# Zero-filling of the routed-row table in DRAM: two fills in flight on two semaphores, an earlier start, and unrolled SP loops

A Trainium2 kernel in raw Bass, reviewed for correctness before it was run.

## The reference

~~~python
import numpy as np
import jax
import jax.numpy as jnp
def _softmax(x, axis=-1):
    return jax.nn.softmax(x, axis=axis)
def _gelu(x):
    return jax.nn.gelu(x, approximate=True)
def _silu(x):
    return jax.nn.silu(x)
def _sigmoid(x):
    return jax.nn.sigmoid(x)
def _layernorm(x, axis=-1, eps=1e-05):
    m = jnp.mean(x, axis=axis, keepdims=True)
    v = jnp.var(x, axis=axis, keepdims=True)
    return (x - m) / jnp.sqrt(v + eps)
def _scatter_add(tgt, idx, src, axis=0):
    return tgt.at[idx].add(src)
def _segment_sum(src, seg, n):
    return jax.ops.segment_sum(src, seg, n)
kernel_name = 'mk_lm_tower_d1_tok_ids512_r4_b3e938'
def setup_inputs(seed: int=0):
    np.random.seed(seed)
    _w = jnp.asarray
    def _rec_inputs():
        import jax
        import jax.numpy as jnp
        _rk = jax.random.key(seed)
        x = jax.random.randint(jax.random.fold_in(_rk, 1), (32, 96), 0, 31983, jnp.int32)
        return x
    x = _rec_inputs()
    def _L0_tok_setup():
        import jax, jax.numpy as jnp
        import numpy as np
        D_MODEL = 128
        D_FF = 512
        VOCAB = 8000
        B, N = (2, 96)
        EPS = 1e-06
        def positional_encoding(n, d):
            pos = np.arange(n)[:, None].astype(np.float64)
            i = np.arange(d)[None, :]
            ang = pos / np.power(10000.0, 2 * (i // 2) / np.float32(d))
            ang[:, 0::2] = np.sin(ang[:, 0::2])
            ang[:, 1::2] = np.cos(ang[:, 1::2])
            return jnp.asarray(ang, dtype=jnp.float32)
        def layer_norm(x, gamma, beta):
            mu = jnp.mean(x, axis=-1, keepdims=True)
            var = jnp.mean(jnp.square(x - mu), axis=-1, keepdims=True)
            return (x - mu) / jnp.sqrt(var + EPS) * gamma + beta
        key = jax.random.key(seed)
        ks = jax.random.split(key, 12)
        s = 0.02
        return {'tokens': jax.random.randint(ks[0], (B, N), 0, VOCAB, dtype=jnp.int32), 'emb': jax.random.normal(ks[1], (VOCAB, D_MODEL), jnp.float32) * s, 'Wq': jax.random.normal(ks[2], (D_MODEL, D_MODEL), jnp.float32) * s, 'bq': jnp.zeros((D_MODEL,), jnp.float32), 'Wk': jax.random.normal(ks[3], (D_MODEL, D_MODEL), jnp.float32) * s, 'bk': jnp.zeros((D_MODEL,), jnp.float32), 'Wv': jax.random.normal(ks[4], (D_MODEL, D_MODEL), jnp.float32) * s, 'bv': jnp.zeros((D_MODEL,), jnp.float32), 'attn_scale': jax.random.normal(ks[5], (D_MODEL,), jnp.float32) * 0.05, 'Wo': jax.random.normal(ks[6], (D_MODEL, D_MODEL), jnp.float32) * s, 'bo': jnp.zeros((D_MODEL,), jnp.float32), 'g1': jnp.ones((D_MODEL,), jnp.float32), 'beta1': jnp.zeros((D_MODEL,), jnp.float32), 'W1': jax.random.normal(ks[7], (D_MODEL, D_FF), jnp.float32) * s, 'bf1': jnp.zeros((D_FF,), jnp.float32), 'W2': jax.random.normal(ks[8], (D_FF, D_MODEL), jnp.float32) * s, 'bf2': jnp.zeros((D_MODEL,), jnp.float32), 'g2': jnp.ones((D_MODEL,), jnp.float32), 'beta2': jnp.zeros((D_MODEL,), jnp.float32)}
    _L0_tok_all = _L0_tok_setup()
    _L0_tok_in = {k: v for k, v in _L0_tok_all.items() if k in ('emb', 'Wq', 'bq', 'Wk', 'bk', 'Wv', 'bv', 'attn_scale', 'Wo', 'bo', 'g1', 'beta1', 'W1', 'bf1', 'W2', 'bf2', 'g2', 'beta2')}
    del _L0_tok_all
    def _L0_attn_setup():
        import jax, jax.numpy as jnp
        import numpy as np
        B, T, K, H = (8, 256, 128, 8)
        key = jax.random.key(seed)
        kx, kq, kk, kv, ko = jax.random.split(key, 5)
        s = 0.02
        return {'x': jax.random.normal(kx, (B, T, K), dtype=jnp.float32), 'Wq': jax.random.normal(kq, (K * H, K), dtype=jnp.float32) * s, 'Wk': jax.random.normal(kk, (K * H, K), dtype=jnp.float32) * s, 'Wv': jax.random.normal(kv, (K * H, K), dtype=jnp.float32) * s, 'Wo': jax.random.normal(ko, (K, K * H), dtype=jnp.float32) * s}
    _L0_attn_all = _L0_attn_setup()
    _L0_attn_in = {k: v for k, v in _L0_attn_all.items() if k in ('Wq', 'Wk', 'Wv', 'Wo')}
    del _L0_attn_all
    def _L0_ffn_setup():
        import jax, jax.numpy as jnp
        import numpy as np
        D, E, DR, K, DFF, DSH = (128, 64, 64, 2, 512, 256)
        TEMP = 0.7
        SHARED_SCALE = 0.25
        EPS = 1e-05
        def _ln(x, g, b):
            m = jnp.mean(x, axis=-1, keepdims=True)
            v = jnp.mean(jnp.square(x - m), axis=-1, keepdims=True)
            return (x - m) * jax.lax.rsqrt(v + EPS) * g + b
        key = jax.random.key(seed)
        ks = jax.random.split(key, 16)
        s = 0.02
        return {'x': jax.random.normal(ks[0], (1, 128, D), dtype=jnp.float32), 'ln1_g': jnp.ones((D,), jnp.float32), 'ln1_b': jnp.zeros((D,), jnp.float32), 'Wr': jax.random.normal(ks[1], (D, DR), jnp.float32) * s, 'codebook': jax.random.normal(ks[2], (E, DR), jnp.float32), 'W1': jax.random.normal(ks[3], (E, D, DFF), jnp.float32) * s, 'b1': jnp.zeros((E, DFF), jnp.float32), 'W2': jax.random.normal(ks[4], (E, DFF, D), jnp.float32) * s, 'b2': jnp.zeros((E, D), jnp.float32), 'Ws1': jax.random.normal(ks[5], (D, DSH), jnp.float32) * s, 'bs1': jnp.zeros((DSH,), jnp.float32), 'Ws2': jax.random.normal(ks[6], (DSH, D), jnp.float32) * s, 'bs2': jnp.zeros((D,), jnp.float32), 'ffln_g': jnp.ones((D,), jnp.float32), 'ffln_b': jnp.zeros((D,), jnp.float32), 'Wf1': jax.random.normal(ks[7], (D, DFF), jnp.float32) * s, 'bf1': jnp.zeros((DFF,), jnp.float32), 'Wf2': jax.random.normal(ks[8], (DFF, D), jnp.float32) * s, 'bf2': jnp.zeros((D,), jnp.float32)}
    _L0_ffn_all = _L0_ffn_setup()
    _L0_ffn_in = {k: v for k, v in _L0_ffn_all.items() if k in ('ln1_g', 'ln1_b', 'Wr', 'codebook', 'W1', 'b1', 'W2', 'b2', 'Ws1', 'bs1', 'Ws2', 'bs2', 'ffln_g', 'ffln_b', 'Wf1', 'bf1', 'Wf2', 'bf2')}
    del _L0_ffn_all
    return {'x': x, 'L0_tok_emb': _L0_tok_in['emb'], 'L0_tok_Wq': _L0_tok_in['Wq'], 'L0_tok_bq': _L0_tok_in['bq'], 'L0_tok_Wk': _L0_tok_in['Wk'], 'L0_tok_bk': _L0_tok_in['bk'], 'L0_tok_Wv': _L0_tok_in['Wv'], 'L0_tok_bv': _L0_tok_in['bv'], 'L0_tok_attn_scale': _L0_tok_in['attn_scale'], 'L0_tok_Wo': _L0_tok_in['Wo'], 'L0_tok_bo': _L0_tok_in['bo'], 'L0_tok_g1': _L0_tok_in['g1'], 'L0_tok_beta1': _L0_tok_in['beta1'], 'L0_tok_W1': _L0_tok_in['W1'], 'L0_tok_bf1': _L0_tok_in['bf1'], 'L0_tok_W2': _L0_tok_in['W2'], 'L0_tok_bf2': _L0_tok_in['bf2'], 'L0_tok_g2': _L0_tok_in['g2'], 'L0_tok_beta2': _L0_tok_in['beta2'], 'L0_attn_Wq': _L0_attn_in['Wq'], 'L0_attn_Wk': _L0_attn_in['Wk'], 'L0_attn_Wv': _L0_attn_in['Wv'], 'L0_attn_Wo': _L0_attn_in['Wo'], 'L0_ffn_ln1_g': _L0_ffn_in['ln1_g'], 'L0_ffn_ln1_b': _L0_ffn_in['ln1_b'], 'L0_ffn_Wr': _L0_ffn_in['Wr'], 'L0_ffn_codebook': _L0_ffn_in['codebook'], 'L0_ffn_W1': _L0_ffn_in['W1'], 'L0_ffn_b1': _L0_ffn_in['b1'], 'L0_ffn_W2': _L0_ffn_in['W2'], 'L0_ffn_b2': _L0_ffn_in['b2'], 'L0_ffn_Ws1': _L0_ffn_in['Ws1'], 'L0_ffn_bs1': _L0_ffn_in['bs1'], 'L0_ffn_Ws2': _L0_ffn_in['Ws2'], 'L0_ffn_bs2': _L0_ffn_in['bs2'], 'L0_ffn_ffln_g': _L0_ffn_in['ffln_g'], 'L0_ffn_ffln_b': _L0_ffn_in['ffln_b'], 'L0_ffn_Wf1': _L0_ffn_in['Wf1'], 'L0_ffn_bf1': _L0_ffn_in['bf1'], 'L0_ffn_Wf2': _L0_ffn_in['Wf2'], 'L0_ffn_bf2': _L0_ffn_in['bf2']}
def reference(x, L0_tok_emb, L0_tok_Wq, L0_tok_bq, L0_tok_Wk, L0_tok_bk, L0_tok_Wv, L0_tok_bv, L0_tok_attn_scale, L0_tok_Wo, L0_tok_bo, L0_tok_g1, L0_tok_beta1, L0_tok_W1, L0_tok_bf1, L0_tok_W2, L0_tok_bf2, L0_tok_g2, L0_tok_beta2, L0_attn_Wq, L0_attn_Wk, L0_attn_Wv, L0_attn_Wo, L0_ffn_ln1_g, L0_ffn_ln1_b, L0_ffn_Wr, L0_ffn_codebook, L0_ffn_W1, L0_ffn_b1, L0_ffn_W2, L0_ffn_b2, L0_ffn_Ws1, L0_ffn_bs1, L0_ffn_Ws2, L0_ffn_bs2, L0_ffn_ffln_g, L0_ffn_ffln_b, L0_ffn_Wf1, L0_ffn_bf1, L0_ffn_Wf2, L0_ffn_bf2):
    import jax
    import jax.numpy as jnp
    def _L0_tok_ref(tokens, emb, Wq, bq, Wk, bk, Wv, bv, attn_scale, Wo, bo, g1, beta1, W1, bf1, W2, bf2, g2, beta2):
        import jax, jax.numpy as jnp
        import numpy as np
        D_MODEL = 128
        D_FF = 512
        VOCAB = 8000
        B, N = (2, 96)
        EPS = 1e-06
        def positional_encoding(n, d):
            pos = np.arange(n)[:, None].astype(np.float64)
            i = np.arange(d)[None, :]
            ang = pos / np.power(10000.0, 2 * (i // 2) / np.float32(d))
            ang[:, 0::2] = np.sin(ang[:, 0::2])
            ang[:, 1::2] = np.cos(ang[:, 1::2])
            return jnp.asarray(ang, dtype=jnp.float32)
        def layer_norm(x, gamma, beta):
            mu = jnp.mean(x, axis=-1, keepdims=True)
            var = jnp.mean(jnp.square(x - mu), axis=-1, keepdims=True)
            return (x - mu) / jnp.sqrt(var + EPS) * gamma + beta
        x = emb[tokens] * jnp.sqrt(jnp.float32(D_MODEL))
        x = x + positional_encoding(N, D_MODEL)[None, :, :]
        q = x @ Wq + bq
        k = x @ Wk + bk
        v = x @ Wv + bv
        scores = jnp.einsum('d,bijd->bij', attn_scale, jnp.tanh(q[:, :, None, :] + k[:, None, :, :]))
        weights = jax.nn.softmax(scores, axis=-1)
        attn = jnp.einsum('bij,bjd->bid', weights, v)
        attn = attn @ Wo + bo
        x = layer_norm(x + attn, g1, beta1)
        h = jax.nn.relu(x @ W1 + bf1)
        y = h @ W2 + bf2
        return layer_norm(x + y, g2, beta2)
    def _L0_attn_ref(x, Wq, Wk, Wv, Wo):
        import jax, jax.numpy as jnp
        import numpy as np
        B, T, K, H = (8, 256, 128, 8)
        b, t, k = x.shape
        h = H
        scale = k ** 0.25
        def proj(W):
            return (x @ W.T).reshape(b, t, h, k).transpose(0, 2, 1, 3)
        q = proj(Wq) / scale
        kk_ = proj(Wk) / scale
        v = proj(Wv)
        dot = jnp.einsum('bhtd,bhsd->bhts', q, kk_)
        causal = jnp.tril(jnp.ones((t, t), dtype=bool))
        dot = jnp.where(causal[None, None], dot, -jnp.inf)
        attn = jax.nn.softmax(dot, axis=-1)
        out = jnp.einsum('bhts,bhsd->bhtd', attn, v)
        out = out.transpose(0, 2, 1, 3).reshape(b, t, h * k)
        return out @ Wo.T
    def _L0_ffn_ref(x, ln1_g, ln1_b, Wr, codebook, W1, b1, W2, b2, Ws1, bs1, Ws2, bs2, ffln_g, ffln_b, Wf1, bf1, Wf2, bf2):
        import jax, jax.numpy as jnp
        import numpy as np
        D, E, DR, K, DFF, DSH = (128, 64, 64, 2, 512, 256)
        TEMP = 0.7
        SHARED_SCALE = 0.25
        EPS = 1e-05
        def _ln(x, g, b):
            m = jnp.mean(x, axis=-1, keepdims=True)
            v = jnp.mean(jnp.square(x - m), axis=-1, keepdims=True)
            return (x - m) * jax.lax.rsqrt(v + EPS) * g + b
        B, S, _ = x.shape
        T = B * S
        h = _ln(x, ln1_g, ln1_b).reshape(T, D)
        r = h @ Wr
        logits = r @ codebook.T / TEMP
        probs = jax.nn.softmax(logits, axis=-1)
        vals, idx = jax.lax.top_k(probs, K)
        w = vals / jnp.sum(vals, axis=-1, keepdims=True)
        combine = jnp.zeros((T, E), x.dtype).at[jnp.arange(T)[:, None], idx].set(w)
        eh = jax.nn.silu(jnp.einsum('td,edf->tef', h, W1) + b1)
        eo = jnp.einsum('tef,efd->ted', eh, W2) + b2
        moe = jnp.einsum('te,ted->td', combine, eo)
        shared = (jax.nn.silu(h @ Ws1 + bs1) @ Ws2 + bs2) * SHARED_SCALE
        hmoe = (moe + shared).reshape(B, S, D)
        f = _ln(hmoe, ffln_g, ffln_b)
        f = jax.nn.silu(f @ Wf1 + bf1) @ Wf2 + bf2
        return x + hmoe + f
    h = _L0_tok_ref(x, L0_tok_emb, L0_tok_Wq, L0_tok_bq, L0_tok_Wk, L0_tok_bk, L0_tok_Wv, L0_tok_bv, L0_tok_attn_scale, L0_tok_Wo, L0_tok_bo, L0_tok_g1, L0_tok_beta1, L0_tok_W1, L0_tok_bf1, L0_tok_W2, L0_tok_bf2, L0_tok_g2, L0_tok_beta2)
    h = h + _L0_attn_ref(_layernorm(h, axis=-1), L0_attn_Wq, L0_attn_Wk, L0_attn_Wv, L0_attn_Wo)
    h = h + _L0_ffn_ref(_layernorm(h, axis=-1), L0_ffn_ln1_g, L0_ffn_ln1_b, L0_ffn_Wr, L0_ffn_codebook, L0_ffn_W1, L0_ffn_b1, L0_ffn_W2, L0_ffn_b2, L0_ffn_Ws1, L0_ffn_bs1, L0_ffn_Ws2, L0_ffn_bs2, L0_ffn_ffln_g, L0_ffn_ffln_b, L0_ffn_Wf1, L0_ffn_bf1, L0_ffn_Wf2, L0_ffn_bf2)
    return h
_drawn_inputs = setup_inputs
def setup_inputs(seed=0):
    import zlib
    import numpy as np
    out = dict(_drawn_inputs(seed))
    spreads = {'L0_tok_bq': (0.0, 2.0),
     'L0_tok_bk': (0.0, 2.0),
     'L0_tok_bv': (0.0, 0.1),
     'L0_tok_bo': (0.0, 0.1),
     'L0_tok_g1': (1.0, 0.2),
     'L0_tok_beta1': (0.0, 0.1),
     'L0_tok_bf1': (0.0, 0.293),
     'L0_tok_bf2': (0.0, 0.1),
     'L0_tok_g2': (1.0, 0.2),
     'L0_tok_beta2': (0.0, 0.1),
     'L0_ffn_ln1_g': (1.0, 0.557),
     'L0_ffn_ln1_b': (0.0, 0.561),
     'L0_ffn_b1': (0.0, 0.784),
     'L0_ffn_b2': (0.0, 0.1),
     'L0_ffn_bs1': (0.0, 0.8),
     'L0_ffn_bs2': (0.0, 0.609),
     'L0_ffn_ffln_g': (1.0, 0.6),
     'L0_ffn_ffln_b': (0.0, 2.0),
     'L0_ffn_bf1': (0.0, 0.662),
     'L0_ffn_bf2': (0.0, 0.1)}
    factors = {'L0_tok_Wq': 198.462,
     'L0_tok_Wk': 37.719,
     'L0_tok_attn_scale': 37.6,
     'L0_attn_Wq': 8.0,
     'L0_attn_Wk': 8.0,
     'L0_ffn_Ws1': 8.0,
     'L0_ffn_Ws2': 8.0}
    for name, (base, spread) in spreads.items():
        noise = np.random.default_rng([zlib.crc32(name.encode()), seed]).standard_normal(out[name].shape)
        drawn = base * np.exp(spread * noise) if base else spread * noise
        out[name] = jnp.asarray(drawn.astype(out[name].dtype))
    for name, factor in factors.items():
        out[name] = (out[name] * factor).astype(out[name].dtype)
    return out
~~~

## The kernel before

This version passed the check below.

Parts that the change does not touch are left out, as marked.

~~~python
from contextlib import ExitStack
import concourse.bass as bass
import numpy as np
from concourse import mybir
F32 = mybir.dt.float32
BF16 = mybir.dt.bfloat16
I32 = mybir.dt.int32
U32 = mybir.dt.uint32
ACT = mybir.ActivationFunctionType
ALU = mybir.AluOpType
AX = mybir.AxisListType
B, N, D = 32, 96, 128
G = 2
PAIRS = B // G
TN = G * N
T = B * N
VOCAB, DFF, H = 8000, 512, 8
FC = DFF // D
E, DR, TOPK, DSH = 64, 64, 2, 256
SC2 = DSH // D
TILE = 128
SLOTS = 16
ROWS_AHEAD = 8
BLOCK = 8
FIXED = 49
LEAST = 3
MOST = -(-((T * TOPK - E) // TILE + E - FIXED) // BLOCK)
MAXT = FIXED + MOST * BLOCK
RESULT_SEMS = 8
SINGLE = 4
ROWS4, TILES3 = 4, 3
NT = T // TILE
NB = NT // G
NBT = G * TILE
RELAY = BLOCK + 1
PAGES = E * T // TILE
FILLS = PAIRS
FILLS_AHEAD = 4
HALF = T // FILLS // 2
DC = D + 1
NO_ID = 8192
SHARED_LATE = 4
RESIDUALS = 3
ROWS_FIRST = 1
QG = 4
SPLIT = 2
QM = N // (QG * SPLIT)
CQ = 3
CPB = QM // CQ
CH = G * CPB
CW = SPLIT * QG * CQ * N
TRING = 4
EARLY = 2
VC = D + 2
EPS_TOK, EPS = 1e-6, 1e-5
SCALE = 1.0 / float(D) ** 0.5
TEMP = 0.7
SHARED = 0.25
MASKED = 2.0 ** 100
WCOLS = 2 * DFF + FC + D
ROWS = ["bo", "g2", "beta2", "bs2", "fbf2"]
FIRST, PAST = -1, PAIRS + 6
SHARED_EARLY = 3
BIG_ORDER = [
# ... lines 65 to 69 left out
T_ORDER = [
    (2, "p1_turn"), (5, "tn_turn"), (3, "xa_turn"), (0, "xs_turn"), (2, "x1_turn"),
]
YA_ORDER = [
# ... lines 74 to 96 left out
BIG_USE, T_USE, YA_USE = (numbered(order) for order in (BIG_ORDER, T_ORDER, YA_ORDER))
for j in range(SHARED_EARLY, NB - SHARED_LATE):
    BIG_USE[f"shared {j}", PAIRS - 1] = len(BIG_USE)
def program(nc, io, out):
    with ExitStack() as ctx:
        def sb(name, shape, dt=F32):
            return ctx.enter_context(nc.sbuf_tensor(name, shape, dt))
        def ps(name):
            return ctx.enter_context(nc.psum_tensor(name, [128, 512], F32))
        rows_dram = nc.dram_tensor("rows_dram", ((PAGES + 1) * TILE, DC), F32).ap()
        x_dram = nc.dram_tensor("x_dram", (T, D), F32).ap()
        eo_dram = nc.dram_tensor("eo_dram", (TOPK * T, D), F32).ap()
# ... lines 109 to 226 left out
        ui = sb("ui", [MAXT, 1], I32)
        tinfo = sb("tinfo", [MAXT, 4])
        ttab = sb("ttab", [1, 2 * MAXT + 2], I32)
        toff = sb("toff", [TILE, ROWS_AHEAD], I32)
        hbT = sb("hbT", [D, 2, TILE])
        act_h = sb("act_h", [D, 2, DFF])
        zeros = act_h[:, :, :].rearrange("p a n -> p (a n)")
        ring = [arena[:, i * CW:(i + 1) * CW] for i in range(TRING)]
        er = arena[:, 0:NT * TOPK * D].rearrange("p (a j d) -> p a j d", a=NB, j=G * TOPK)
# ... lines 236 to 241 left out
        fn = gT_cols[:, 8 * D:10 * D].rearrange("p (g d) -> p g d", g=G)
        fstat = sb("fstat", [128, G, 6])
        fmv = sb("fmv", [128, G, 2])
        fve = sb("fve", [128, G])
        frstd = sb("frstd", [128, G])
        b_s, b_qk, b_o, b_t, b_y = ps("b_s"), ps("b_qk"), ps("b_o"), ps("b_t"), ps("b_y")
        big = [ps("big0"), ps("big1"), ps("big2")]
        p_score = b_s[:, 0:SPLIT * N].rearrange("p (s n) -> p s n", s=SPLIT)
        p_q = b_qk[:, 0:TN]
        p_k = b_qk[:, TN:2 * TN]
        p_vp = b_y[0:N, 0:G * D].rearrange("p (g n) -> p g n", g=G)
        p_rT = b_y[0:DR, 0:TN]
        p_lg = b_y[0:N, 288:288 + G * E].rearrange("p (g e) -> p g e", g=G)
        p_att = b_y[0:N, 0:G * VC].rearrange("p (g n) -> p g n", g=G)
        p_y = b_y[0:N, 0:G * D].rearrange("p (g n) -> p g n", g=G)
        p_ranks = b_y[0:N, 320:320 + G * E]
        p_rank = p_ranks.rearrange("p (g n) -> p g n", g=G)
        p_o = b_o[0:N, 0:G * D].rearrange("p (g n) -> p g n", g=G)
        s = {n: ctx.enter_context(nc.semaphore("s_" + n)) for n in [
            "ids", "ld_a", "ld_b", "late", "consts", "gate", "pool_c", "setup_mm", "setup",
            "raw_mm", "raw_ev", "emb0", "emb1", "emb2", "xs", "kept", "xs_t", "qk", "queries", "add", "tanh", "score",
            "nmax", "exp1", "p1t", "vp", "att", "x1h", "x1_t", "x1T", "f", "y2",
            "h0_rows", "xa", "xa_t", "hg", "hv", "s2", "rs2", "pn",
            "nmax2", "halved", "t2", "o_init", "att2", "res", "tn", "tn_t", "r", "lg",
            "hot", "ohs", "cum", "oh", "rank_ps", "slot", "tid", "scat", "gap_e", "chain",
            "big0_ev", "big1_ev", "big2_ev", "t_ev", "ya_ev",
            *[f"{m}_{n}" for m in ("var", "rstd") for n in ("x1", "x2", "h0", "h1")],
            "x_st", "relaid", "gaps_t", "ysh", "cnt", "tinfo", "trow", "ttab", "zeros", "filled", "x_back", "toff",
            *[f"w{i}" for i in range(SLOTS)], *[f"{n}{r}" for n in ("h", "st") for r in range(ROWS_AHEAD)],
            "tr", "hbT", "g1", "silu", "g2", "eo",
            *[f"er{i}" for i in range(RESULT_SEMS)], "sh_ps", "sh", "ys", "fve", "frstd", "fn", "fT_ps",
            "fT", "f1", "fa", "f2", "of", "out"]}
        s_w = [s[f"w{i}"] for i in range(SLOTS)]
        s_h, s_st = ([s[f"{n}{r}"] for r in range(ROWS_AHEAD)] for n in ("h", "st"))
        s_big = [s["big0_ev"], s["big1_ev"], s["big2_ev"]]
        block = ctx.enter_context(nc.Block())
        def gate(eng, sem, value):
            eng.wait_ge(sem, value)
            eng.sem_inc(s["gate"], 1)
        def bank(p, what):
            return big[BIG_USE[what, p] % 3]
        def bank_free(p, what):
            use = BIG_USE[what, p]
            return s_big[use % 3], use // 3
        def big_read(p, what):
            use = BIG_USE[what, p]
            return s_big[use % 3], use // 3 + 1
        def shared_bank(j):
            return bank(PAIRS - 1, f"shared {j}") if j < NB - SHARED_LATE else big[j % 2]
        def blocks_less(eng, n):
            at = MAXT + n
            return eng.value_load(ttab[0:1, at:at + 1], min_val=LEAST - n, max_val=MOST - n)
        def number(t):
            return t if known(t) else t[0] * BLOCK + (FIXED + t[1])
        def of_ring(t, size):
            return (t if known(t) else FIXED + t[1]) % size
        def uses(t, size):
            if known(t):
                return t // size + 1
            r = FIXED + t[1]
            return t[0] + len(range(r % size, FIXED, size)) + 1
        def later(t, n):
            return t + n if t + n < FIXED else (0, t + n - FIXED)
        def result_sem(j):
            return j if j < SINGLE else SINGLE + (j - SINGLE) // 2
        def next_tile(t):
            if known(t):
                return t + 1 if t + 1 < FIXED else (0, 0)
            return (t[0], t[1] + 1) if t[1] + 1 < BLOCK else (t[0] + 1, 0)
        def tile_less(t, n):
            if known(t):
                return t - n
            if t[1] >= n:
                return (t[0], t[1] - n)
            return (t[0] - 1, t[1] - n + BLOCK) if not known(t[0]) or t[0] > 0 else FIXED + t[1] - n
        def load_rows(eng, t):
            r = of_ring(t, ROWS_AHEAD)
            page = eng.value_load(ttab[0:1, bass.ds(number(t) + (MAXT + 2), 1)], min_val=0, max_val=PAGES)
            eng.dma_start(hrow[r], rows_dram.rearrange("(t p) c -> t p c", p=TILE)[bass.ds(page, 1), :, :]
                         .rearrange("a p c -> (a p) c")).then_inc(s_h[r], 16)
# ... lines 322 to 326 left out
        def _(sp):
            def load(dst, src, sem):
                sp.dma_start(dst, src).then_inc(sem, 16)
            load(tok_i[:, :], io["x"], s["ids"])
            load(ident[:, :], io["ident"], s["ld_a"])
            load(pe_rows[:, :], io["pe"], s["ld_a"])
            load(wqk[:, 0, :], io["L0_tok_Wq"], s["ld_a"])
            load(wqk[:, 1, :], io["L0_tok_Wk"], s["ld_a"])
            load(cols[:, :], io["cols"], s["ld_a"])
            sp.wait_ge(s["emb0"], 16 * G)
            load(wvT[:, :], io["tok_WvT"], s["ld_b"])
            load(wo[:, :], io["L0_tok_Wo"], s["ld_b"])
            for n in ROWS:
                load(rows[n][:, :], io["row_" + n].partition_broadcast(128), s["ld_b"])
            for i, n in enumerate(["Wq", "Wk", "Wv", "WoT"]):
                load(raw[:, i, :].rearrange("p (h d) -> p h d", h=H),
                     io["attn_" + n].rearrange("(h k) d -> k h d", h=H), s["late"])
            load(w1[:, :], io["L0_tok_W1"], s["late"])
            load(w2[:, :, :], io["L0_tok_W2"].rearrange("(c p) n -> p c n", p=D), s["late"])
            load(mask[:, :], io["mask"], s["late"])
            load(wr[:, :], io["L0_ffn_Wr"], s["late"])
            load(cbT[:, :], io["cbT"], s["late"])
            load(tri[:, :], io["tri"], s["late"])
            load(shift_eye[:, :], io["shift_eye"], s["late"])
            load(ws1[:, :], io["L0_ffn_Ws1"], s["late"])
            load(ws2[:, :, :], io["L0_ffn_Ws2"].rearrange("(c p) n -> p c n", p=D), s["late"])
            load(wf1[:, :], io["L0_ffn_Wf1"], s["late"])
            load(wf2[:, :, :], io["L0_ffn_Wf2"].rearrange("(c p) n -> p c n", p=D), s["late"])
            sp.wait_ge(s["zeros"], 1)
            def fill(f, before=None):
                if before is not None:
                    gate(sp, s["filled"], before)
                parts = rows_dram[0:PAGES * TILE, :].rearrange("(e q r) c -> q e (r c)", e=E, r=HALF)
                for h in range(2):
                    sp.dma_start(
                        parts[bass.ds(f * 2 + h, 1), :, :].rearrange("q e (a n) -> (q e) a n", a=FILLS),
                        zeros[h * E:(h + 1) * E, 0:HALF * DC // FILLS].unsqueeze(1)
                        .to_broadcast([E, FILLS, HALF * DC // FILLS])).then_inc(s["filled"], 16)
            def store_x(p):
                gate(sp, s["res"], p + 1)
                sp.dma_start(x_dram[bass.ds(p * TN, TN), :].rearrange("(g n) d -> n g d", g=G),
                             pair_of(res, p)).then_inc(s["x_st"], 16)
            sp.wait_ge(s["ya_ev"], YA_USE["attend1", 0] + 1)
            sp.dma_start(rows_dram[PAGES * TILE:, :], zeros[:, 0:DC]).then_inc(s["filled"], 16)
            for f in range(FILLS_AHEAD):
                fill(f, 32 * f + 16)
            store_x(0)
            with sp.Fori(1, FILLS - FILLS_AHEAD + 1) as p:
                store_x(p)
                fill(p + (FILLS_AHEAD - 1), 32 * (p + (FILLS_AHEAD - 1)) + 16)
            with sp.Fori(FILLS - FILLS_AHEAD + 1, PAIRS) as p:
                store_x(p)
            sp.wait_ge(s["ttab"], 1)
            def load_expert(t):
                slot = of_ring(t, SLOTS)
                e = sp.value_load(ttab[0:1, bass.ds(number(t), 1)], min_val=0, max_val=E - 1)
                sp.dma_start(wslot[:, slot, :], io["wpack"][bass.ds(e, 1), :, :]).then_inc(s_w[slot], 16)
            def next_expert(t):
                if known(t):
                    sp.wait_ge(s["eo"], t + 1)
                else:
                    gate(sp, s["eo"], number(t) + 1)
                load_expert(later(t, SLOTS) if known(t) else (t[0] + 1, t[1]))
            for t in range(ROWS_FIRST):
                load_expert(t)
            sp.wait_ge(s["scat"], 16 * TOPK * B)
            load_rows(sp, 0)
            for t in range(1, ROWS_AHEAD):
                load_rows(sp, t)
                load_expert(t + ROWS_FIRST - 1)
            for t in range(ROWS_AHEAD + ROWS_FIRST - 1, SLOTS):
                load_expert(t)
            for t in range(FIXED):
                if t == BLOCK:
                    sp.wait_ge(s["x_st"], 16 * PAIRS)
                    load(xr.rearrange("p j (g d) -> p (j g) d", g=G), x_dram.rearrange("(q r) d -> r q d", r=TILE),
                         s["x_back"])
                if t + SLOTS < FIXED + BLOCK:
                    next_expert(t)
            blocks = blocks_less(sp, 0)
            with sp.Fori(0, blocks - 1) as v:
                for r in range(BLOCK):
                    next_expert((v, r))
            for r in range(ROWS_AHEAD):
                gate(sp, s_st[of_ring((0, r), ROWS_AHEAD)], (blocks + (uses((0, r), ROWS_AHEAD) - 1)) * 16)
            def load_results(first, past):
                load(er[:, first:past, :, :].rearrange("p a (g k) d -> p (a g) (k d)", k=TOPK),
# ... lines 414 to 419 left out
            def store_out(p):
                gate(sp, s["of"], p + 1)
                sp.dma_start(out.rearrange("b n d -> (b n) d")[bass.ds(p * NBT, NBT), :]
                             .rearrange("(g r) d -> r g d", g=G), of[:, :, :]).then_inc(s["out"], 16)
            store_out(0)
            with sp.Fori(1, NB) as p:
                store_out(p)
            sp.wait_ge(s["out"], 16 * NB)
        @block.gpsimd
        def _(pool):
# ... lines 430 to 450 left out
            pool.iota(iota_t[:, :], [[1, 1]], base=0, channel_multiplier=1,
                      allow_small_or_imprecise_dtypes=True).then_inc(s["pool_c"], 1)
            pool.memset(zeros, 0.0).then_inc(s["zeros"], 1)
            def setup(p):
                if p:
                    return
                pool.wait_ge(s["late"], 16 * 15)
                pool.tensor_copy(ident_h[:, :], ident[0:N, 0:N])
                pool.tensor_copy(mask_h[:, :], mask[:, :]).then_inc(s["halved"], 1)
            def keep_x(p):
                if p == 0:
                    pool.wait_ge(s["setup"], 1)
                pool.wait_ge(s["xs"], p + 1)
                pool.tensor_tensor(pair_of(res, p), xs[:, :, :], v_bias[:, :].unsqueeze(1).to_broadcast([N, G, D]),
                                   ALU.add).then_inc(s["kept"], 1)
            def gather_emb(p, g):
                if p < EARLY:
                    return
                if g == 0:
                    wait(pool, s["xs"], p if p > EARLY else 0)
                b = p * G + g
                gather_rows(emb[:, g, :], eidx[:, b:b + 1], s["emb2"])
# ... lines 473 to 479 left out
            def normalise(p, k):
                pool.wait_ge(s["rs2"], 4 * p + k + 1)
                v = pr[:, 4 * k:4 * k + 4, :]
                pool.tensor_tensor(v, v, rs2[:, 4 * k:4 * k + 4].unsqueeze(2).to_broadcast([N, 4, N]),
                                   ALU.mult).then_inc(s["pn"], 1)
            def residual(p):
                pool.wait_ge(s["tn"], p + 1)
                for g in range(G):
                    last = pool.tensor_scalar(pair_of(res, p)[:, g, :], tn[:, g, :], grow[:, g:g + 1],
                                              mv["h1"][:, g, 0:1], ALU.mult, ALU.add)
                last.then_inc(s["res"], 1)
            def cum_pair(p):
                pool.wait_ge(s["rank_ps"], p + 1)
                pool.tensor_tensor(cums[:, 0, :], cums[:, 1, :], ohs[:, 1, :], ALU.add).then_inc(s["cum"], 1)
            def both_hot(p):
                wait(pool, s["cum"], p)
                pool.wait_ge(s["hot"], p + 1)
                pool.tensor_tensor(ohs[:, :, :], oh[:, :, 0, :], oh[:, :, 1, :], ALU.add).then_inc(s["ohs"], 1)
            def counted(p):
                pool.wait_ge(s["ohs"], p + 1)
                pool.tensor_tensor(cums[:, 1, :], cums[:, 0, :], ohs[:, 0, :], ALU.add).then_inc(s["oh"], 1)
            def keep_rows(p):
                wait(pool, s["scat"], p * 16 * G * TOPK)
                pool.wait_ge(s["tn"], p + 1)
                pool.tensor_copy(rows_now[:, :, 0:D].rearrange("p (g k) d -> p g k d", g=G),
                                 tn[:, :, :].unsqueeze(2).to_broadcast([N, G, TOPK, D]))
                pool.tensor_copy(rows_now[:, :, D], of_pair(choice, p)).then_inc(s["tid"], 1)
            def scatter_rows(p, g):
                if g == 0:
                    pool.wait_ge(s["tid"], p + 1)
                    pool.wait_ge(s["filled"], 32 * p + 48)
                    pool.wait_ge(s["slot"], p + 1)
                for k in range(TOPK):
                    j = g * TOPK + k
                    at_col = p * G * TOPK + j
                    pool.indirect_dma_start(
                        rows_dram, bass.IndirectOffsetOnAxis(ap=slots[:, at_col:at_col + 1].bitcast(U32), axis=0),
                        rows_now[:, j, :], None, bounds_check=E * T - 1,
                        oob_is_err=False).then_inc(s["scat"], 16)
            def body(n):
                at(n, 0, keep_x)
                at(n, -1, gather_emb, 0)
                at(n, 4, normalise, 3)
                at(n, 2, root, "x1")
                at(n, 5, both_hot)
                at(n, 5, counted)
                at(n, -1, gather_emb, 1)
                at(n, 5, keep_rows)
                at(n, 3, normalise, 0)
                at(n, 4, roots_h1)
                at(n, 5, scatter_rows, 0)
                at(n, 5, cum_pair)
                at(n, 4, residual)
                at(n, 2, setup)
                at(n, 2, root, "x2")
                at(n, 3, normalise, 1)
                at(n, 2, root, "h0")
                at(n, 3, normalise, 2)
                at(n, 5, scatter_rows, 1)
            in_turns(body)
            def store_rows(t):
                if known(t):
                    pool.wait_ge(s["eo"], t + 1)
                else:
                    gate(pool, s["eo"], number(t) + 1)
                r = of_ring(t, ROWS_AHEAD)
                pool.indirect_dma_start(
                    eo_dram, bass.IndirectOffsetOnAxis(ap=toff[:, r:r + 1].bitcast(U32), axis=0),
                    eo[r], None, bounds_check=TOPK * T - 1, oob_is_err=False).then_inc(s_st[r], 16)
            def weigh():
                pool.wait_ge(s["gaps_t"], 1)
                pool.tensor_tensor(gap_e[:, :], base_e[:, :], gaps_t[:, :], ALU.pow).then_inc(s["gap_e"], 1)
            for t in range(FIXED):
                store_rows(t)
# ... lines 554 to 565 left out
        def _(act):
# ... lines 567 to 596 left out
            def products(p):
                if p:
                    return
                for i in range(4):
                    act.wait_ge(s["raw_mm"], i + 1)
                    act.activation((mh if i < 2 else vo)[:, (i % 2) * 512:(i % 2 + 1) * 512],
                                   [big[0], big[1], big[2], b_o][i][:, :], ACT.Identity,
                                   scale=-SCALE if i < 2 else 1.0).then_inc(s["raw_ev"], 1)
            def xaT_copy(p):
                wait(act, s["hv"], 4 * p)
# ... lines 607 to 622 left out
                wait(act, s["t2"], 4 * p - 3 + k)
                act.wait_ge(s["nmax2"], 4 * p + k + 1)
                for j in range(4):
                    h = 4 * k + j
                    last = act.activation(pr[:, h, :], bank(p, f"scores {k}")[0:N, j * N:(j + 1) * N], ACT.Exp,
                                          bias=mx2[:, h:h + 1], scale=-1.0, accum_out=es2[:, h:h + 1])
                last.then_inc(big_read(p, f"scores {k}")[0], 1)
            def prT_copy(p, k):
                wait(act, s["att2"], 4 * p - 3 + k)
                act.wait_ge(s["t2"], 4 * p + k + 1)
                act.activation(prT[:, 4 * k:4 * k + 4, :].rearrange("p a n -> p (a n)"),
                               bank(p, f"pr_turn {k}")[0:N, 0:4 * N], ACT.Identity)\
                    .then_inc(big_read(p, f"pr_turn {k}")[0], 1)
            def hT_affine(p):
                act.wait_ge(s["tn_t"], p + 1)
                act.activation(hall[:, p, :], b_t[:, 0:TN],
                               ACT.Identity, bias=ln1_b, scale=ln1_g).then_inc(s["t_ev"], 1)
            def v_copy(p):
                wait(act, s["att"], p)
                act.wait_ge(s["vp"], p + 1)
                act.activation(vrow[:, :, 0:D], p_vp, ACT.Identity).then_inc(s["ya_ev"], 1)
            def rT_copy(p):
                wait(act, s["lg"], p)
                act.wait_ge(s["r"], p + 1)
                act.activation(rT[:, :], p_rT, ACT.Identity).then_inc(s["ya_ev"], 1)
            def silu_shared(j):
                if j == 0:
                    act.wait_ge(s["filled"], 16 + 32 * FILLS)
                    act.preload_act_table(ACT.Silu)
                if j >= 2:
                    act.wait_ge(s["ys"], j - 1)
                act.wait_ge(s["sh_ps"], j + 1)
                for c in range(SC2):
                    last = act.activation(sh[:, j % 2, c, :], shared_bank(j)[:, c * NBT:(c + 1) * NBT], ACT.Silu,
                                          bias=bs1[:, c:c + 1])
                last.then_inc(big_read(PAIRS - 1, f"shared {j}")[0] if j < NB - SHARED_LATE else s["sh"], 1)
            def body(n):
                at(n, 1, tanh, 1)
                at(n, 4, vv_copy, 1)
                at(n, 1, tanh, 2)
                at(n, 4, exp2, 1)
                at(n, 4, vv_copy, 2)
                at(n, 1, tanh, 3)
                at(n, 5, hT_affine)
                at(n, 4, exp2, 2)
                at(n, 4, vv_copy, 3)
                at(n, 5, rT_copy)
                at(n, 4, exp2, 3)
                at(n, 3, xaT_copy)
                at(n, 4, prT_copy, 0)
                at(n, 4, prT_copy, 1)
                at(n, 1, tanh, 4)
                at(n, 3, g_copy, 0)
                at(n, 3, g_copy, 1)
                at(n, 4, prT_copy, 2)
# ... lines 678 to 697 left out
            def next_rows(t):
                if known(t):
                    act.wait_ge(s["toff"], t + 1)
                else:
                    gate(act, s["toff"], number(t) + 1)
# ... lines 703 to 745 left out
        def _(dve):
# ... lines 747 to 773 left out
            def queries(p):
                wait(dve, s["add"], p * CH)
                dve.wait_ge(s["qk"], p + 1)
                dve.tensor_scalar(qT[:, :], p_q, bqk[:, :], None, ALU.add).then_inc(s["queries"], 1)
            def add(p, c):
                if c == 0:
# ... lines 780 to 823 left out
            def means(p, n):
                if n == "h1":
                    wait(dve, s["res"], p)
                ch.wait_for("stat_" + n)
                for g in range(G):
# ... lines 829 to 846 left out
            def x1_rows(p):
                dve.wait_ge(s["kept"], p + 1)
                ch.wait_for("rsum")
                for g in range(G):
                    last = dve.scalar_tensor_tensor(x1[:, g, :], p_att[:, g, 0:D], rsum[:, g:g + 1],
                                                    pair_of(res, p)[:, g, :], ALU.mult, ALU.add)
                last.then_inc(s["ya_ev"], 1)
            def x1_stats(p):
                dve.wait_ge(s["ya_ev"], YA_USE["attend1", p] + 1)
                stats("x1", x1)
            def x1_norm(p):
# ... lines 858 to 866 left out
            def x2_rows(p):
                ch.wait_for("mv_x2")
                for g in range(G):
                    last = dve.scalar_tensor_tensor(xg[:, g, :], p_y[:, g, :], mv["x2"][:, g, 0:1],
                                                    row["g2"][:, :], ALU.subtract, ALU.mult)
                last.then_inc(s["ya_ev"], 1)
            def x2_norm(p):
                wait(dve, s["o_init"], p)
                dve.wait_ge(s["ya_ev"], YA_USE["ffn2", p] + 1)
                dve.wait_ge(s["rstd_x2"], p + 1)
                for g in range(G):
# ... lines 878 to 910 left out
            def route(p):
# ... lines 912 to 916 left out
                for g in range(G):
                    last = dve.max_index(topi[:, g, :], top[:, g, :], p_lg[:, g, :])
                last.then_inc(s["ya_ev"], 1)
                dve.tensor_tensor(gaps[:, p * G:(p + 1) * G], top[:, :, 1], top[:, :, 0], ALU.subtract)
            def chosen(p):
                dve.wait_ge(s["ya_ev"], YA_USE["logits", p] + 1)
                ch.link(dve.tensor_copy(of_pair(topf, p).rearrange("p (g k) -> p g k", g=G), topi[:, :, 0:TOPK]))
                ch.mark("topf")
# ... lines 925 to 931 left out
            def ranks(p):
                dve.wait_ge(s["rank_ps"], p + 1)
                for g in range(G):
                    for k in range(TOPK):
                        j = g * TOPK + k
                        last = dve.tensor_tensor_reduce(rjunk[:, j, :], p_rank[:, g, :], oh[:, g, k, :], 1.0, 0.0,
                                                        ALU.mult, ALU.add, rank[:, j:j + 1])
                last.then_inc(s["ya_ev"], 1)
                dve.wait_ge(s["ya_ev"], YA_USE["ranks", p] + 1)
                ch.link(dve.scalar_tensor_tensor(of_pair(slotf, p), of_pair(topf, p), float(T), rank[:, :],
                                                 ALU.mult, ALU.add))
                ch.wait()
                dve.tensor_scalar(of_pair(slots, p), of_pair(slotf, p), 1.0, None, ALU.mult).then_inc(s["slot"], 1)
            def shared_rows(j):
                dve.wait_ge(s["ys"], j + 1)
                dve.scalar_tensor_tensor(ysh[:, j, :].rearrange("p (g d) -> p g d", g=G),
                                         [b_s, b_qk][j % 2][:, 0:NBT].rearrange("p (g d) -> p g d", g=G), SHARED,
                                         bs2q[:, :].unsqueeze(1).to_broadcast([128, G, D]), ALU.mult, ALU.add)\
                    .then_inc(s["ysh"], 1)
            def body(n):
                at(n, 4, mask_max, 2)
# ... lines 953 to 997 left out
            in_turns(body)
            dve.wait_ge(s["cnt"], 1)
            ch.link(dve.tensor_scalar(cnti[:, :], b_t[0:MAXT, 0:E], float(TILE - 1), None, ALU.add))
            ch.wait()
# ... lines 1002 to 1033 left out
            for n in range(2):
                last = dve.tensor_scalar(tinfo[:, 1 + n:2 + n], tcol[:, 6:7], float(LEAST), float(n),
                                         ALU.max, ALU.subtract)
            last.then_inc(s["tinfo"], 1)
            dve.wait_ge(s["trow"], 1)
            dve.tensor_copy(ttab[0:1, :], b_y[0:1, 0:2 * MAXT + 2]).then_inc(s["ttab"], 1)
            dve.wait_ge(s["ttab"], 1)
            for j in range(2, NB - SHARED_LATE):
                shared_rows(j)
            def hb_affine(t):
# ... lines 1044 to 1049 left out
                dve.tensor_scalar(toff[:, r:r + 1], hrow[r][:, D:DC], float(NO_ID), None, ALU.add)\
                    .then_inc(s["toff"], 1)
            def eo_copy(t):
                dve.wait_ge(s["g2"], number(t) + 1)
# ... lines 1054 to 1056 left out
            def take_relaid():
                dve.wait_ge(s["relaid"], 1)
                dve.tensor_copy(gaps_t[:, :].rearrange("p (m a) -> p a m", a=TILES3),
                                b_y[:, NT * TOPK:NT * (TOPK + 1)].rearrange("p (a m) -> p a m", a=TILES3))\
                    .then_inc(s["gaps_t"], 1)
            def weights(i):
                if i == 0:
# ... lines 1064 to 1071 left out
            def add_fbf2(i):
                if i == 0:
                    dve.wait_ge(s["x_back"], 16)
                for j in range(3 * i, 3 * i + 3):
                    v = xr[:, j, :].rearrange("p (g d) -> p g d", g=G)
# ... lines 1077 to 1100 left out
            def mixture(j):
# ... lines 1102 to 1115 left out
                ch.wait()
                dve.tensor_scalar(fve[:, :], fmv[:, :, 1], EPS, None, ALU.add).then_inc(s["fve"], 1)
                ch.link(dve.tensor_tensor(rh[j % RESIDUALS], hm[:, :, :], xr[:, j, :].rearrange("p (g d) -> p g d", g=G),
                                          ALU.add))
# ... lines 1120 to 1144 left out
        def _(pe):
# ... lines 1146 to 1186 left out
            def v_rows(p):
                if p == 0:
                    pe.wait_ge(s["setup"], 1)
                wait(pe, s["ya_ev"], YA_USE["v_rows", p])
                pe.wait_ge(s["t_ev"], T_USE["xs_turn", p] + 1)
                for g in range(G):
                    last = pe.matmul(p_vp[:, g, :], xT[:, g * N:(g + 1) * N], wvo[:, :], start=True, stop=True)
                last.then_inc(s["vp"], 1)
            def products(p):
                if p:
                    return
                pe.wait_ge(s["setup"], 1)
                pe.wait_ge(s["late"], 16 * 15)
                for i in range(4):
                    half = [big[0], big[1], big[2], b_o][i]
# ... lines 1202 to 1207 left out
            def p1_turn(p):
# ... lines 1209 to 1212 left out
                last.then_inc(s["p1t"], 1)
            def attend1(p):
                wait(pe, s["ya_ev"], YA_USE["attend1", p])
                pe.wait_ge(s["ya_ev"], YA_USE["v_rows", p] + 1)
                pe.wait_ge(s["t_ev"], T_USE["p1_turn", p] + 1)
                for g in range(G):
# ... lines 1219 to 1234 left out
            def ffn2(p):
                wait(pe, s["ya_ev"], YA_USE["ffn2", p])
                pe.wait_ge(s["t_ev"], T_USE["x1_turn", p] + 1)
                pe.wait_ge(*big_read(p, "ffn1 0"))
# ... lines 1239 to 1302 left out
            def router(p):
                wait(pe, s["ya_ev"], YA_USE["router", p])
                pe.wait_ge(s["t_ev"], T_USE["tn_turn", p] + 1)
                pe.matmul(p_rT, wr[:, :], hall[:, p, :], start=True, stop=True).then_inc(s["r"], 1)
            def logits(p):
                wait(pe, s["ya_ev"], YA_USE["logits", p])
                pe.wait_ge(s["ya_ev"], YA_USE["router", p] + 1)
                for g in range(G):
                    last = pe.matmul(p_lg[:, g, :], rT[:, g * N:(g + 1) * N], cbT[:, :], start=True, stop=True)
                last.then_inc(s["lg"], 1)
            def ranks(p):
                wait(pe, s["ya_ev"], YA_USE["ranks", p])
                pe.wait_ge(s["oh"], p + 1)
                pe.matmul(p_ranks, tri[:, :], ohs[:, :, :].rearrange("p g e -> p (g e)"), start=True, stop=False)
# ... lines 1317 to 1319 left out
            def shared1(j):
                if j < NB - SHARED_LATE:
                    pe.wait_ge(*bank_free(PAIRS - 1, f"shared {j}"))
                elif j >= NB - SHARED_LATE + 2:
                    pe.wait_ge(s["sh"], j - 1 - (NB - SHARED_LATE))
# ... lines 1325 to 1328 left out
            def shared2(j):
                if j == 0:
                    pe.wait_ge(s["exp1"], PAIRS)
                elif j == 1:
                    pe.wait_ge(s["add"], CH * PAIRS)
                else:
                    pe.wait_ge(s["ysh"], j - 1)
                if j < NB - SHARED_LATE:
                    pe.wait_ge(*big_read(PAIRS - 1, f"shared {j}"))
                else:
                    pe.wait_ge(s["sh"], j + 1 - (NB - SHARED_LATE))
# ... lines 1340 to 1397 left out
            shared1(3)
            pe.wait_ge(s["cum"], PAIRS)
            pe.wait_ge(s["slot"], PAIRS)
            pe.matmul(b_t[0:MAXT, 0:E], ones[:, 0:MAXT], cum, start=True, stop=True).then_inc(s["cnt"], 1)
            shared2(2)
            shared1(4)
            shared2(3)
            pe.wait_ge(s["tinfo"], 1)
            for c, at_col in ((0, 0), (3, MAXT + 2)):
                pe.matmul(b_y[0:1, at_col:at_col + MAXT], tinfo[:, c:c + 1], ident[0:MAXT, 0:MAXT],
                          start=True, stop=True)
            for i in range(2):
                last = pe.matmul(b_y[0:1, MAXT + i:MAXT + i + 1], tinfo[:, 1 + i:2 + i],
                                 ident[0:MAXT, 0:1], start=True, stop=True)
            last.then_inc(s["trow"], 1)
            for j in range(5, NB - SHARED_LATE):
                shared1(j)
                shared2(j - 1)
            shared2(NB - SHARED_LATE - 1)
            def relay():
                pe.wait_ge(s["slot"], PAIRS)
                apart = gaps[:, :].rearrange("p (m b) -> p m b", b=ROWS4)
                m = NT // TILES3
                for a in range(TILES3):
                    for b in (a, a + 1):
                        eye = shift_eye[:, N + a * TILE - b * N:N + a * TILE - b * N + TILE]
                        last = pe.matmul(b_y[:, NT * TOPK + a * m:NT * TOPK + (a + 1) * m], eye, apart[:, :, b],
                                         start=(b == a), stop=(b > a))
                last.then_inc(s["relaid"], 1)
            def tile_turn(t):
                if not known(t) or t > 0:
# ... lines 1429 to 1459 left out
            for j in range(NB - SHARED_LATE - 3, NB - SHARED_LATE):
                pe.wait_ge(*big_read(PAIRS - 1, f"shared {j}"))
            pe.wait_ge(s["ysh"], NB - SHARED_LATE)
            for t in range(FIXED):
                expert1(t)
# ... lines 1465 to 1490 left out
            def last2(j):
                if known(j) and j == 0:
                    pe.wait_ge(s["ysh"], NB)
                else:
                    pe.wait_ge(s["of"], j)
# ... lines 1496 to 1553 left out
def kernel(**inputs):
# ... lines 1555 to 1558 left out
    io = {n: nc.dram_tensor("in_" + n, a.shape, mybir.dt.from_np(a.dtype), kind="ExternalInput").ap()
          for n, a in arrays.items()}
    out = nc.dram_tensor("out", (B, N, D), F32, kind="ExternalOutput").ap()
# ... lines 1562 to 1565 left out
~~~

## The change

The SP queue zero-fills `rows_dram` in 16 parts while the token tower runs, and each pair's scatter may start only when its part is filled. The change lets two fills be in flight at once by giving even and odd fills their own completion semaphores, so that fill `f` waits only for fill `f - 2`. It starts the fills as soon as the weight loads have landed, rather than after the first pair's attention. It also unrolls SP's store-and-fill loops, so that every wait has a constant value and needs no `gate`.

~~~diff
--- before.py
+++ after.py
@@ -265,9 +265,9 @@
             "nmax2", "halved", "t2", "o_init", "att2", "res", "tn", "tn_t", "r", "lg",
             "hot", "ohs", "cum", "oh", "rank_ps", "slot", "tid", "scat", "gap_e", "chain",
             "big0_ev", "big1_ev", "big2_ev", "t_ev", "ya_ev",
             *[f"{m}_{n}" for m in ("var", "rstd") for n in ("x1", "x2", "h0", "h1")],
-            "x_st", "relaid", "gaps_t", "ysh", "cnt", "tinfo", "trow", "ttab", "zeros", "filled", "x_back", "toff",
+            "x_st", "relaid", "gaps_t", "ysh", "cnt", "tinfo", "trow", "ttab", "zeros", "filled", "filled1", "x_back", "toff",
             *[f"w{i}" for i in range(SLOTS)], *[f"{n}{r}" for n in ("h", "st") for r in range(ROWS_AHEAD)],
             "tr", "hbT", "g1", "silu", "g2", "eo",
             *[f"er{i}" for i in range(RESULT_SEMS)], "sh_ps", "sh", "ys", "fve", "frstd", "fn", "fT_ps",
             "fT", "f1", "fa", "f2", "of", "out"]}
@@ -290,8 +290,10 @@
             return bank(PAIRS - 1, f"shared {j}") if j < NB - SHARED_LATE else big[j % 2]
         def blocks_less(eng, n):
             at = MAXT + n
             return eng.value_load(ttab[0:1, at:at + 1], min_val=LEAST - n, max_val=MOST - n)
+        def fill_done(f):
+            return (s["filled1"], 32 * (f // 2 + 1)) if f % 2 else (s["filled"], 16 + 32 * (f // 2 + 1))
         def number(t):
             return t if known(t) else t[0] * BLOCK + (FIXED + t[1])
         def of_ring(t, size):
             return (t if known(t) else FIXED + t[1]) % size
@@ -352,30 +354,32 @@
             load(ws2[:, :, :], io["L0_ffn_Ws2"].rearrange("(c p) n -> p c n", p=D), s["late"])
             load(wf1[:, :], io["L0_ffn_Wf1"], s["late"])
             load(wf2[:, :, :], io["L0_ffn_Wf2"].rearrange("(c p) n -> p c n", p=D), s["late"])
             sp.wait_ge(s["zeros"], 1)
-            def fill(f, before=None):
-                if before is not None:
-                    gate(sp, s["filled"], before)
+            def fill(f):
+                if f == 0:
+                    sp.wait_ge(s["filled"], 16)
+                elif f >= 2:
+                    sp.wait_ge(*fill_done(f - 2))
                 parts = rows_dram[0:PAGES * TILE, :].rearrange("(e q r) c -> q e (r c)", e=E, r=HALF)
                 for h in range(2):
                     sp.dma_start(
                         parts[bass.ds(f * 2 + h, 1), :, :].rearrange("q e (a n) -> (q e) a n", a=FILLS),
                         zeros[h * E:(h + 1) * E, 0:HALF * DC // FILLS].unsqueeze(1)
-                        .to_broadcast([E, FILLS, HALF * DC // FILLS])).then_inc(s["filled"], 16)
+                        .to_broadcast([E, FILLS, HALF * DC // FILLS])).then_inc(fill_done(f)[0], 16)
             def store_x(p):
-                gate(sp, s["res"], p + 1)
+                sp.wait_ge(s["res"], p + 1)
                 sp.dma_start(x_dram[bass.ds(p * TN, TN), :].rearrange("(g n) d -> n g d", g=G),
                              pair_of(res, p)).then_inc(s["x_st"], 16)
-            sp.wait_ge(s["ya_ev"], YA_USE["attend1", 0] + 1)
+            sp.wait_ge(s["late"], 16 * 15)
             sp.dma_start(rows_dram[PAGES * TILE:, :], zeros[:, 0:DC]).then_inc(s["filled"], 16)
             for f in range(FILLS_AHEAD):
-                fill(f, 32 * f + 16)
+                fill(f)
             store_x(0)
-            with sp.Fori(1, FILLS - FILLS_AHEAD + 1) as p:
+            for p in range(1, FILLS - FILLS_AHEAD + 1):
                 store_x(p)
-                fill(p + (FILLS_AHEAD - 1), 32 * (p + (FILLS_AHEAD - 1)) + 16)
-            with sp.Fori(FILLS - FILLS_AHEAD + 1, PAIRS) as p:
+                fill(p + (FILLS_AHEAD - 1))
+            for p in range(FILLS - FILLS_AHEAD + 1, PAIRS):
                 store_x(p)
             sp.wait_ge(s["ttab"], 1)
             def load_expert(t):
                 slot = of_ring(t, SLOTS)
@@ -506,9 +510,11 @@
                 pool.tensor_copy(rows_now[:, :, D], of_pair(choice, p)).then_inc(s["tid"], 1)
             def scatter_rows(p, g):
                 if g == 0:
                     pool.wait_ge(s["tid"], p + 1)
-                    pool.wait_ge(s["filled"], 32 * p + 48)
+                    if p:
+                        pool.wait_ge(*fill_done(p - 1))
+                    pool.wait_ge(*fill_done(p))
                     pool.wait_ge(s["slot"], p + 1)
                 for k in range(TOPK):
                     j = g * TOPK + k
                     at_col = p * G * TOPK + j
@@ -646,9 +652,10 @@
                 act.wait_ge(s["r"], p + 1)
                 act.activation(rT[:, :], p_rT, ACT.Identity).then_inc(s["ya_ev"], 1)
             def silu_shared(j):
                 if j == 0:
-                    act.wait_ge(s["filled"], 16 + 32 * FILLS)
+                    act.wait_ge(*fill_done(FILLS - 2))
+                    act.wait_ge(*fill_done(FILLS - 1))
                     act.preload_act_table(ACT.Silu)
                 if j >= 2:
                     act.wait_ge(s["ys"], j - 1)
                 act.wait_ge(s["sh_ps"], j + 1)
~~~

## The check

The check is the build for the chip, then a run in the instruction-level simulator with its race detector on. The run must end, and the outputs must be finite and agree with the reference within bounds. The ways it can end:

A. it passes
B. a data race: two accesses to the same memory (SBUF, PSUM or DRAM) that nothing orders, a PSUM bank conflict among them
C. a semaphore race: a wait that different increments can meet, or an increment or clear that is not ordered with a wait and can change what the wait sees
D. deadlock or hang: instructions wait on each other for ever, whether the build finds the cycle, the simulator stops, or the run times out
E. NaN or inf turns up in an output or on the way
F. wrong values: finite, but they differ from the reference by more than the check allows
G. a read of memory that was never written or still holds another tile's data, or an access out of bounds
H. the build refuses the kernel: no space, an operand or instruction that the hardware rules do not allow, or a check of the builder such as low-precision accumulation
I. the chip stops the program with an error

## The review, before the run

The semaphore arithmetic carries the most risk.

**`filled` and `filled1`.** The tail-page DMA adds 16 to `filled`. Each fill issues two DMAs of 16, so 32.
- Even fills target 48, 80, …, and f=14 gives 16+32·8 = 272.
- Odd fills target 32, 64, …, and f=15 gives 256.
- The real totals are 16+8·32 = 272 and 8·32 = 256, so no wait is out of reach.

**Can another increment satisfy a wait early?** Fill 0 waits for `filled` ≥ 16. Fill `f` waits for `fill_done(f - 2)`, the full count of the previous user of the same semaphore. At any time only one fill's two DMAs are raising a semaphore, and every wait asks for both. The pair sharing one semaphore is as before. Fill 1 starts `filled1` from 0 with nothing earlier on it.

**Scatter against fill.** Fill `f` writes `q = 2f, 2f+1`, which is rows 192f to 192f+191 of each expert's region. After pairs 0..p a rank is below 192(p+1), so pair p needs fills 0..p. `scatter_rows` waits for `fill_done(p - 1)` and `fill_done(p)`. These cover both parities, and each semaphore's order covers the older fills. Later fills touch other rows; they were already unordered with the scatters before. `p` is a Python integer here: the neighbouring code tests `if p == 0` and indexes `YA_USE` with it.

**Fill against fill.** Fills `f` and `f+1` are now unordered. They write different `q` slices of `parts`, the same strided shape as the two unordered `h` DMAs of one fill that passed before. Both only read `zeros`.

**`zeros` is `act_h`.** Pool's memset comes before `sp.wait_ge(s["zeros"], 1)`, which is kept. The engine that reuses the buffer waits in `silu_shared(0)` for `fill_done(14)` and `fill_done(15)`. These are the complete totals, tail page included.

**Row loads.** SP reads pages after `scat` ≥ 16·64 = 1024. Pool's last scatters were issued after waits on fills 14 and 15, so SP is ordered behind all fills although it waits itself only up to fill 13. The tail page is covered because `filled` ≥ 48 includes its 16.

**The removed `ya_ev` wait.** It protected neither `zeros` nor `rows_dram`; neither belongs to the first attention step. Its replacement `late` ≥ 16·15 counts four `raw` loads and eleven others, all issued earlier on SP, so it is met. Later SP work has its own waits: `store_x` on `res`, and the loads on `ttab`, `scat` and `x_st`.

**Deadlock.** Fills 0–3 need no tower result. Fill p+3 follows `store_x(p)`, so fill `f` needs `residual(f-3)`. That runs at turn f+1 on Pool, ahead of `scatter_rows(f)` at turn f+5. The fill wait on `f - 2` depends only on DMAs already issued. There is no cycle.

**Unrolled loops.** `range(1, 13)` stores 1..12 and fills 4..15; `range(13, 16)` stores the last three. That makes 16 stores for `x_st` = 256, and 16 fills. `store_x(0)` and the first fills already used constant indices in these access patterns. Dropping `gate` matches `next_expert`, which uses a plain `wait_ge` for known values. No shown code waits on `gate`.

**Limits.** The list grows to about 146 semaphores, under the 256 on the core, of which some are reserved. One fill row is 96·129/16 = 774 elements of the 1024 in `zeros`. Numerics are untouched.

The place that deserves the least trust is the newly unordered pair of fills together with the scatters on `rows_dram`, since a coarse view of their strided writes would overlap. The already unordered `h` pair closes it. A leftover wait on the old total of 528 in the omitted lines would hang, but every reader of `filled` that is shown was changed.

A 0.93, B 0.02, C 0.015, D 0.015, E 0.002, F 0.005, G 0.005, H 0.006, I 0.002

Forecast: A

## The result

The version passed the check.

## An earlier try

An earlier version of this change failed with a semaphore race:

~~~text
SemaphoreRace: SP (I-87) waits for semaphore $182 s_filled >= 16, which can be met by SP (I-83) (incremented it to 16) and also by SP (I-85) (incremented it to 48): on hardware the wait may pass after either.
~~~

From that version to this one:

~~~diff
--- before.py
+++ after.py
@@ -350,19 +350,19 @@
             load(cbT[:, :], io["cbT"], s["late"])
             load(tri[:, :], io["tri"], s["late"])
             load(shift_eye[:, :], io["shift_eye"], s["late"])
             load(ws1[:, :], io["L0_ffn_Ws1"], s["late"])
             load(ws2[:, :, :], io["L0_ffn_Ws2"].rearrange("(c p) n -> p c n", p=D), s["late"])
             load(wf1[:, :], io["L0_ffn_Wf1"], s["late"])
             load(wf2[:, :, :], io["L0_ffn_Wf2"].rearrange("(c p) n -> p c n", p=D), s["late"])
             sp.wait_ge(s["zeros"], 1)
             def fill(f):
-                if f == 1:
+                if f == 0:
                     sp.wait_ge(s["filled"], 16)
                 elif f >= 2:
                     sp.wait_ge(*fill_done(f - 2))
                 parts = rows_dram[0:PAGES * TILE, :].rearrange("(e q r) c -> q e (r c)", e=E, r=HALF)
                 for h in range(2):
                     sp.dma_start(
                         parts[bass.ds(f * 2 + h, 1), :, :].rearrange("q e (a n) -> (q e) a n", a=FILLS),
                         zeros[h * E:(h + 1) * E, 0:HALF * DC // FILLS].unsqueeze(1)
                         .to_broadcast([E, FILLS, HALF * DC // FILLS])).then_inc(fill_done(f)[0], 16)
~~~

## Which parts matter

Each of these was run through the same check:

- the change without its part at lines 510 to 510 (from `pool.wait_ge(s["filled"], 32 * p + 48)`) of the kernel before: deadlocked ("DeadlockException: Deadlock detected! / simulate(): machine quiescent with 22 timeline(s) still parked — deadlock: /   core 0 I-10677: parked on SemWait { wait: SyncWait { sync_type: semaphore, id: 164, ant_name: Some("s_ya_ev"), wait_mode: sem_ge_imm, wait_value: Some(41), wait_reg: None }, receive_overhead_ns: 12 }")
- the change without its part at lines 650 to 650 (from `act.wait_ge(s["filled"], 16 + 32 * FILLS)`) of the kernel before: deadlocked ("DeadlockException: Deadlock detected! / simulate(): machine quiescent with 38 timeline(s) still parked — deadlock: /   core 0 I-12879: parked on DeviceAcquire { device: Engine { engine: PE, component: WAIT_STAGE }, role: OTHER, parts: DeviceParts { mask: 65535, mode: 0 } }")

## Why

The check wants two things here. Every wait must have a single set of increments that can meet it, and every wait must be reachable.

**One fill per semaphore.** `fill_done` gives even fills `filled` and odd fills `filled1`. Before it issues, fill `f >= 2` runs `sp.wait_ge(*fill_done(f - 2))`, the full count of the previous fill on the same semaphore. The two DMAs of one fill do raise a semaphore together, but every fill count asks for both. So `filled` climbs 16, 48, 80, … 272 and `filled1` climbs 32, 64, … 256, and no later fill can stand in for an earlier one.

**The first step.** The tail-page DMA also adds 16 to `filled`. `if f == 0: sp.wait_ge(s["filled"], 16)` stands before fill 0's DMAs, so at that wait only the tail page can have raised the semaphore.

The earlier try had the same wait under `f == 1`. Fill 0 could then be issued with the tail page still in flight, and 16 could be met by either. The tool said so: ">= 16, which can be met by SP (I-83) (incremented it to 16) and also by SP (I-85) (incremented it to 48)". The values fit: 16 for the tail page, then 32 for fill 0. Moving that one condition is the whole difference to the version that passes.

**Pool's waits.** `pool.wait_ge(*fill_done(p))` asks for fill `p` on its own semaphore. Pair `p` writes ranks below 192(p + 1), which lie in fills 0 to `p`. Fill `p - 1` was already waited for by `scatter_rows(p - 1, 0)` on the same engine, so the extra wait on `fill_done(p - 1)` looks redundant. Leaving only that wait out was not run.

With the old wait, `32 * p + 48`, the kernel deadlocked. On the new `filled` that count means even fills up to `2p`. Taking `at(n, k, ...)` to run pair `n - k`, the code order is:
- Pool, turn 9: `scatter_rows(4, 0)`, then `residual(5)`.
- SP: `store_x(5)`, then `fill(8)`.

Pool's scatter waits for 176, which needs fill 8. `store_x(5)`, ahead of fill 8, waits for `residual(5)`, behind the scatter. That is a cycle.

The count that can never come, 304 at pair 8 against a total of 272, lies further on. The message agrees that it was not reached. A waiter is parked on `s_ya_ev` at 41, while the shown code adds six per pair, so finishing the ranks of pairs 0 to 7 takes at least 48. Pool's wait on `filled` is not among the printed text.

**Activation's wait.** `silu_shared(0)` waits for fills 14 and 15, the final totals 272 and 256, before the zero buffer `act_h` can be used again. With the old `16 + 32 * FILLS` it waits for 528. Nothing raises `filled` past 272, so this is no cycle but a count that never comes; the run deadlocked.

**Fill against fill, fill against scatter.** Fills `f` and `f + 1` are now unordered, but they write different `q` slices of `parts`. Later fills touch rows that the current scatter cannot reach. The race detector accepted both.

**Not settled.** The earlier start on `late`, the unrolled loops and the dropped `gate` calls have no run of their own. Whether the change is faster is not shown.

## On a chip

The pass does not say how two fills in flight, started earlier, share time with the other DMAs; the Trainium skill's DMA page says that all issuing engines' DMAs run on the same 16 DMA engines and interleave. The same page says that only the full count on a semaphore means that data has landed, which is what the fill waits ask for. No chip run is shown.

## The review in hindsight

The review was right, and the step that decided it was "Fill 0 waits for `filled` ≥ 16", followed by the claim that only one fill's two DMAs raise a semaphore at any time. That is exactly the point on which the earlier try failed.

Its total of 272 for `filled` is also what the run with Activation's old wait turns on; by the code order, the run with Pool's old wait stops earlier, at the cycle. It said that a leftover wait on 528 would hang, and the run with Activation's old wait deadlocked.

Two smaller points could have been sharper. It put the least trust in overlapping writes to `rows_dram`, while all three failures shown are semaphore failures: one race and two deadlocks. It also used the wait on `fill_done(p - 1)` to cover the other parity without noting that Pool had already made that wait in `scatter_rows(p - 1, 0)`. Neither changes the forecast.

## What to carry to other kernels

When one DMA semaphore is split in two, recompute the total of each and check every reader on every engine: here an old count left in one reader deadlocked, once through a cycle long before the total ran out. Check also the first use: where a wait asks for the count of a one-off DMA alone, the next DMA on that semaphore must be issued only once its engine is ordered behind that count, as by waiting for it, itself or through another engine's wait. The Trainium skill's DMA page gives the reason, since two DMAs in flight on one semaphore can fill a count together before the first has fully landed.
